# The closing residual of the MoE block and final layer norm: a GpSimd-built residual tensor reusing the `emb` storage, with its handshake to VectorE

A Trainium2 kernel in raw Bass, reviewed for correctness before it was run.

## The reference

~~~python
import numpy as np
import jax
import jax.numpy as jnp
def _softmax(x, axis=-1):
    return jax.nn.softmax(x, axis=axis)
def _gelu(x):
    return jax.nn.gelu(x, approximate=True)
def _silu(x):
    return jax.nn.silu(x)
def _sigmoid(x):
    return jax.nn.sigmoid(x)
def _layernorm(x, axis=-1, eps=1e-05):
    m = jnp.mean(x, axis=axis, keepdims=True)
    v = jnp.var(x, axis=axis, keepdims=True)
    return (x - m) / jnp.sqrt(v + eps)
def _scatter_add(tgt, idx, src, axis=0):
    return tgt.at[idx].add(src)
def _segment_sum(src, seg, n):
    return jax.ops.segment_sum(src, seg, n)
kernel_name = 'mk_vit_tower_postln_d1_tok_img256_r4_991035'
def setup_inputs(seed: int=0):
    np.random.seed(seed)
    _w = jnp.asarray
    def _rec_inputs():
        import jax
        import jax.numpy as jnp
        _rk = jax.random.key(seed)
        x = -0.000222058 + 0.999998 * jax.random.normal(jax.random.fold_in(_rk, 1), (16, 3, 128, 128), jnp.float32)
        return x
    x = _rec_inputs()
    def _L0_tok_setup():
        import jax, jax.numpy as jnp
        import numpy as np
        P = 16
        NUM_HEADS = 8
        WINDOW = 64
        def _layer_norm(x, w, b, eps=1e-05):
            mu = jnp.mean(x, axis=-1, keepdims=True)
            var = jnp.var(x, axis=-1, keepdims=True)
            return (x - mu) * jax.lax.rsqrt(var + eps) * w + b
        def _sinusoidal_pe(num_patches, num_features, dtype):
            pos = jnp.arange(num_patches, dtype=jnp.float32)[:, None]
            i = jnp.arange(0, num_features, 2, dtype=jnp.float32)
            div = jnp.exp(-jnp.log(10000.0) * i / num_features)
            ang = pos * div
            pe = jnp.stack([jnp.sin(ang), jnp.cos(ang)], axis=-1).reshape(num_patches, num_features)
            return pe.astype(dtype)
        def _ffn(x, w1, b1, w2, b2):
            h = jax.nn.gelu(jnp.einsum('bnd,hd->bnh', x, w1) + b1)
            return jnp.einsum('bnh,dh->bnd', h, w2) + b2
        def _windowed_attention(x, qkv_w, qkv_b, proj_w, proj_b):
            B, N, D = x.shape
            hd = D // NUM_HEADS
            qkv = jnp.einsum('bnd,ed->bne', x, qkv_w) + qkv_b
            qkv = qkv.reshape(B, N, 3, NUM_HEADS, hd)
            q, k, v = (qkv[:, :, 0], qkv[:, :, 1], qkv[:, :, 2])
            nw = N // WINDOW
            q = q.reshape(B, nw, WINDOW, NUM_HEADS, hd).transpose(0, 3, 1, 2, 4)
            k = k.reshape(B, nw, WINDOW, NUM_HEADS, hd).transpose(0, 3, 1, 2, 4)
            v = v.reshape(B, nw, WINDOW, NUM_HEADS, hd).transpose(0, 3, 1, 2, 4)
            scale = 1.0 / jnp.sqrt(jnp.asarray(hd, x.dtype))
            scores = jnp.einsum('bhwqd,bhwkd->bhwqk', q, k) * scale
            attn = jax.nn.softmax(scores, axis=-1)
            out = jnp.einsum('bhwqk,bhwkd->bhwqd', attn, v)
            out = out.transpose(0, 2, 3, 1, 4).reshape(B, N, D)
            return jnp.einsum('bnd,ed->bne', out, proj_w) + proj_b
        key = jax.random.key(seed)
        ks = jax.random.split(key, 8)
        D, HF = (64, 256)
        s = lambda fan: 1.0 / np.sqrt(fan)
        return {'x': jax.random.normal(ks[0], (32, 3, 128, 128), jnp.float32), 'conv_w': jax.random.normal(ks[1], (D, 3, P, P), jnp.float32) * s(3 * P * P), 'conv_b': jnp.zeros((D,), jnp.float32), 'ln_w': jnp.ones((D,), jnp.float32), 'ln_b': jnp.zeros((D,), jnp.float32), 'qkv_w': jax.random.normal(ks[2], (3 * D, D), jnp.float32) * s(D), 'qkv_b': jnp.zeros((3 * D,), jnp.float32), 'proj_w': jax.random.normal(ks[3], (D, D), jnp.float32) * s(D), 'proj_b': jnp.zeros((D,), jnp.float32), 'ff_w1': jax.random.normal(ks[4], (HF, D), jnp.float32) * s(D), 'ff_b1': jnp.zeros((HF,), jnp.float32), 'ff_w2': jax.random.normal(ks[5], (D, HF), jnp.float32) * s(HF), 'ff_b2': jnp.zeros((D,), jnp.float32)}
    _L0_tok_all = _L0_tok_setup()
    _L0_tok_in = {k: v for k, v in _L0_tok_all.items() if k in ('conv_w', 'conv_b', 'ln_w', 'ln_b', 'qkv_w', 'qkv_b', 'proj_w', 'proj_b', 'ff_w1', 'ff_b1', 'ff_w2', 'ff_b2')}
    del _L0_tok_all
    def _L0_attn_setup():
        import jax, jax.numpy as jnp
        import numpy as np
        import math
        EMBED_DIM = 64
        SEQ_LEN = 1024
        BATCH = 4
        NUM_SCALES = (24.0, 720.0)
        key = jax.random.key(seed)
        ks = jax.random.split(key, 8)
        d = EMBED_DIM
        x = jax.random.normal(ks[0], (BATCH, SEQ_LEN, d), dtype=jnp.float32)
        s = 1.0 / math.sqrt(d)
        Wq = jax.random.uniform(ks[1], (d, d), jnp.float32, -s, s)
        bq = jax.random.uniform(ks[2], (d,), jnp.float32, -s, s)
        Wk = jax.random.uniform(ks[3], (d, d), jnp.float32, -s, s)
        bk = jax.random.uniform(ks[4], (d,), jnp.float32, -s, s)
        Wv = jax.random.uniform(ks[5], (d, d), jnp.float32, -s, s)
        bv = jax.random.uniform(ks[6], (d,), jnp.float32, -s, s)
        beta = jnp.ones((len(NUM_SCALES),), dtype=jnp.float32)
        return {'x': x, 'Wq': Wq, 'bq': bq, 'Wk': Wk, 'bk': bk, 'Wv': Wv, 'bv': bv, 'beta': beta}
    _L0_attn_all = _L0_attn_setup()
    _L0_attn_in = {k: v for k, v in _L0_attn_all.items() if k in ('Wq', 'bq', 'Wk', 'bk', 'Wv', 'bv', 'beta')}
    del _L0_attn_all
    def _L0_ffn_setup():
        import jax, jax.numpy as jnp
        import numpy as np
        B, T, C = (64, 96, 64)
        NH, NKV = (4, 2)
        HD = C // NH
        NREP = NH // NKV
        NE, TOPK = (8, 2)
        HID = int(8 / 3 * C)
        EPS_RMS = 1e-06
        def _rope_tables(t_len):
            inv_freq = 1.0 / 10000.0 ** (np.arange(0, HD, 2, dtype=np.float32) / HD)
            t = np.arange(t_len, dtype=np.float32)
            freqs = np.outer(t, inv_freq)
            emb = np.concatenate([freqs, freqs], axis=-1)
            return (jnp.asarray(np.cos(emb)), jnp.asarray(np.sin(emb)))
        def _rotate_half(x):
            h = x.shape[-1] // 2
            return jnp.concatenate([-x[..., h:], x[..., :h]], axis=-1)
        def _rmsnorm(v, w):
            return v * jax.lax.rsqrt(jnp.mean(v * v, axis=-1, keepdims=True) + EPS_RMS) * w
        key = jax.random.key(seed)
        ks = jax.random.split(key, 10)
        s = lambda k, shape: jax.random.normal(k, shape, jnp.float32) * 0.02
        return {'x': jax.random.normal(ks[0], (B, T, C), jnp.float32), 'ln1_w': jnp.ones((C,), jnp.float32), 'ln2_w': jnp.ones((C,), jnp.float32), 'wq': s(ks[1], (NH * HD, C)), 'wk': s(ks[2], (NKV * HD, C)), 'wv': s(ks[3], (NKV * HD, C)), 'wo': s(ks[4], (C, C)), 'router_w': s(ks[5], (NE, C)), 'w1': s(ks[6], (NE, HID, C)), 'w2': s(ks[7], (NE, C, HID)), 'w3': s(ks[8], (NE, HID, C))}
    _L0_ffn_all = _L0_ffn_setup()
    _L0_ffn_in = {k: v for k, v in _L0_ffn_all.items() if k in ('ln1_w', 'ln2_w', 'wq', 'wk', 'wv', 'wo', 'router_w', 'w1', 'w2', 'w3')}
    del _L0_ffn_all
    return {'x': x, 'L0_tok_conv_w': _L0_tok_in['conv_w'], 'L0_tok_conv_b': _L0_tok_in['conv_b'], 'L0_tok_ln_w': _L0_tok_in['ln_w'], 'L0_tok_ln_b': _L0_tok_in['ln_b'], 'L0_tok_qkv_w': _L0_tok_in['qkv_w'], 'L0_tok_qkv_b': _L0_tok_in['qkv_b'], 'L0_tok_proj_w': _L0_tok_in['proj_w'], 'L0_tok_proj_b': _L0_tok_in['proj_b'], 'L0_tok_ff_w1': _L0_tok_in['ff_w1'], 'L0_tok_ff_b1': _L0_tok_in['ff_b1'], 'L0_tok_ff_w2': _L0_tok_in['ff_w2'], 'L0_tok_ff_b2': _L0_tok_in['ff_b2'], 'L0_attn_Wq': _L0_attn_in['Wq'], 'L0_attn_bq': _L0_attn_in['bq'], 'L0_attn_Wk': _L0_attn_in['Wk'], 'L0_attn_bk': _L0_attn_in['bk'], 'L0_attn_Wv': _L0_attn_in['Wv'], 'L0_attn_bv': _L0_attn_in['bv'], 'L0_attn_beta': _L0_attn_in['beta'], 'L0_ffn_ln1_w': _L0_ffn_in['ln1_w'], 'L0_ffn_ln2_w': _L0_ffn_in['ln2_w'], 'L0_ffn_wq': _L0_ffn_in['wq'], 'L0_ffn_wk': _L0_ffn_in['wk'], 'L0_ffn_wv': _L0_ffn_in['wv'], 'L0_ffn_wo': _L0_ffn_in['wo'], 'L0_ffn_router_w': _L0_ffn_in['router_w'], 'L0_ffn_w1': _L0_ffn_in['w1'], 'L0_ffn_w2': _L0_ffn_in['w2'], 'L0_ffn_w3': _L0_ffn_in['w3']}
def reference(x, L0_tok_conv_w, L0_tok_conv_b, L0_tok_ln_w, L0_tok_ln_b, L0_tok_qkv_w, L0_tok_qkv_b, L0_tok_proj_w, L0_tok_proj_b, L0_tok_ff_w1, L0_tok_ff_b1, L0_tok_ff_w2, L0_tok_ff_b2, L0_attn_Wq, L0_attn_bq, L0_attn_Wk, L0_attn_bk, L0_attn_Wv, L0_attn_bv, L0_attn_beta, L0_ffn_ln1_w, L0_ffn_ln2_w, L0_ffn_wq, L0_ffn_wk, L0_ffn_wv, L0_ffn_wo, L0_ffn_router_w, L0_ffn_w1, L0_ffn_w2, L0_ffn_w3):
    import jax
    import jax.numpy as jnp
    def _L0_tok_ref(x, conv_w, conv_b, ln_w, ln_b, qkv_w, qkv_b, proj_w, proj_b, ff_w1, ff_b1, ff_w2, ff_b2):
        import jax, jax.numpy as jnp
        import numpy as np
        P = 16
        NUM_HEADS = 8
        WINDOW = 64
        def _layer_norm(x, w, b, eps=1e-05):
            mu = jnp.mean(x, axis=-1, keepdims=True)
            var = jnp.var(x, axis=-1, keepdims=True)
            return (x - mu) * jax.lax.rsqrt(var + eps) * w + b
        def _sinusoidal_pe(num_patches, num_features, dtype):
            pos = jnp.arange(num_patches, dtype=jnp.float32)[:, None]
            i = jnp.arange(0, num_features, 2, dtype=jnp.float32)
            div = jnp.exp(-jnp.log(10000.0) * i / num_features)
            ang = pos * div
            pe = jnp.stack([jnp.sin(ang), jnp.cos(ang)], axis=-1).reshape(num_patches, num_features)
            return pe.astype(dtype)
        def _ffn(x, w1, b1, w2, b2):
            h = jax.nn.gelu(jnp.einsum('bnd,hd->bnh', x, w1) + b1)
            return jnp.einsum('bnh,dh->bnd', h, w2) + b2
        def _windowed_attention(x, qkv_w, qkv_b, proj_w, proj_b):
            B, N, D = x.shape
            hd = D // NUM_HEADS
            qkv = jnp.einsum('bnd,ed->bne', x, qkv_w) + qkv_b
            qkv = qkv.reshape(B, N, 3, NUM_HEADS, hd)
            q, k, v = (qkv[:, :, 0], qkv[:, :, 1], qkv[:, :, 2])
            nw = N // WINDOW
            q = q.reshape(B, nw, WINDOW, NUM_HEADS, hd).transpose(0, 3, 1, 2, 4)
            k = k.reshape(B, nw, WINDOW, NUM_HEADS, hd).transpose(0, 3, 1, 2, 4)
            v = v.reshape(B, nw, WINDOW, NUM_HEADS, hd).transpose(0, 3, 1, 2, 4)
            scale = 1.0 / jnp.sqrt(jnp.asarray(hd, x.dtype))
            scores = jnp.einsum('bhwqd,bhwkd->bhwqk', q, k) * scale
            attn = jax.nn.softmax(scores, axis=-1)
            out = jnp.einsum('bhwqk,bhwkd->bhwqd', attn, v)
            out = out.transpose(0, 2, 3, 1, 4).reshape(B, N, D)
            return jnp.einsum('bnd,ed->bne', out, proj_w) + proj_b
        B, C, H, W = x.shape
        D = conv_w.shape[0]
        nH, nW = (H // P, W // P)
        patches = x.reshape(B, C, nH, P, nW, P).transpose(0, 2, 4, 1, 3, 5).reshape(B, nH * nW, C * P * P)
        h = jnp.einsum('bnp,dp->bnd', patches, conv_w.reshape(D, -1)) + conv_b
        h = _layer_norm(h, ln_w, ln_b)
        h = h + _sinusoidal_pe(h.shape[1], D, h.dtype)
        identity = h
        h = _ffn(h, ff_w1, ff_b1, ff_w2, ff_b2)
        h = _windowed_attention(h, qkv_w, qkv_b, proj_w, proj_b)
        h = h + identity
        identity = h
        h = _ffn(h, ff_w1, ff_b1, ff_w2, ff_b2)
        return h + identity
    def _L0_attn_ref(x, Wq, bq, Wk, bk, Wv, bv, beta):
        import jax, jax.numpy as jnp
        import numpy as np
        import math
        EMBED_DIM = 64
        SEQ_LEN = 1024
        BATCH = 4
        NUM_SCALES = (24.0, 720.0)
        d = x.shape[-1]
        seq_len = x.shape[1]
        sqrt_d = jnp.asarray(math.sqrt(d), x.dtype)
        Q = jnp.einsum('bsd,ed->bse', x, Wq) + bq
        K = jnp.einsum('bsd,ed->bse', x, Wk) + bk
        V = jnp.einsum('bsd,ed->bse', x, Wv) + bv
        attn = jnp.einsum('bse,bte->bst', Q, K) / sqrt_d
        idx = jnp.arange(seq_len, dtype=jnp.float32)
        absdiff = jnp.abs(idx[:, None] - idx[None, :])
        two_pi = jnp.asarray(2.0 * math.pi, jnp.float32)
        bias = jnp.zeros((seq_len, seq_len), dtype=jnp.float32)
        for n, T in enumerate(NUM_SCALES):
            bias = bias + beta[n] * jnp.cos(two_pi * absdiff / T)
        scores = jax.nn.softmax(attn + bias[None, :, :], axis=-1)
        return jnp.einsum('bst,bte->bse', scores, V)
    def _L0_ffn_ref(x, ln1_w, ln2_w, wq, wk, wv, wo, router_w, w1, w2, w3):
        import jax, jax.numpy as jnp
        import numpy as np
        B, T, C = (64, 96, 64)
        NH, NKV = (4, 2)
        HD = C // NH
        NREP = NH // NKV
        NE, TOPK = (8, 2)
        HID = int(8 / 3 * C)
        EPS_RMS = 1e-06
        def _rope_tables(t_len):
            inv_freq = 1.0 / 10000.0 ** (np.arange(0, HD, 2, dtype=np.float32) / HD)
            t = np.arange(t_len, dtype=np.float32)
            freqs = np.outer(t, inv_freq)
            emb = np.concatenate([freqs, freqs], axis=-1)
            return (jnp.asarray(np.cos(emb)), jnp.asarray(np.sin(emb)))
        def _rotate_half(x):
            h = x.shape[-1] // 2
            return jnp.concatenate([-x[..., h:], x[..., :h]], axis=-1)
        def _rmsnorm(v, w):
            return v * jax.lax.rsqrt(jnp.mean(v * v, axis=-1, keepdims=True) + EPS_RMS) * w
        Bx, Tx, Cx = x.shape
        h = _rmsnorm(x, ln1_w)
        q = (h @ wq.T).reshape(Bx, Tx, NH, HD).transpose(0, 2, 1, 3)
        k = (h @ wk.T).reshape(Bx, Tx, NKV, HD).transpose(0, 2, 1, 3)
        v = (h @ wv.T).reshape(Bx, Tx, NKV, HD).transpose(0, 2, 1, 3)
        cos, sin = _rope_tables(Tx)
        cos, sin = (cos[None, None], sin[None, None])
        q = q * cos + _rotate_half(q) * sin
        k = k * cos + _rotate_half(k) * sin
        k = jnp.repeat(k, NREP, axis=1)
        v = jnp.repeat(v, NREP, axis=1)
        scores = jnp.einsum('bhtd,bhsd->bhts', q, k) / jnp.sqrt(jnp.float32(HD))
        causal = jnp.tril(jnp.ones((Tx, Tx), dtype=bool))
        scores = jnp.where(causal[None, None], scores, jnp.float32(-1e+30))
        att = jax.nn.softmax(scores, axis=-1)
        y = jnp.einsum('bhts,bhsd->bhtd', att, v).transpose(0, 2, 1, 3).reshape(Bx, Tx, Cx)
        x = x + y @ wo.T
        flat = _rmsnorm(x, ln2_w).reshape(-1, Cx)
        probs = jax.nn.softmax(flat @ router_w.T, axis=-1)
        tp, ti = jax.lax.top_k(probs, TOPK)
        tp = tp / (jnp.sum(tp, axis=-1, keepdims=True) + 1e-09)
        weights = jnp.sum(tp[..., None] * jax.nn.one_hot(ti, NE, dtype=flat.dtype), axis=1)
        out = jnp.zeros_like(flat)
        for e in range(NE):
            hh = jax.nn.silu(flat @ w1[e].T) * (flat @ w3[e].T)
            out = out + weights[:, e:e + 1] * (hh @ w2[e].T)
        return x + out.reshape(Bx, Tx, Cx)
    h = _L0_tok_ref(x, L0_tok_conv_w, L0_tok_conv_b, L0_tok_ln_w, L0_tok_ln_b, L0_tok_qkv_w, L0_tok_qkv_b, L0_tok_proj_w, L0_tok_proj_b, L0_tok_ff_w1, L0_tok_ff_b1, L0_tok_ff_w2, L0_tok_ff_b2)
    h = _layernorm(h + _L0_attn_ref(h, L0_attn_Wq, L0_attn_bq, L0_attn_Wk, L0_attn_bk, L0_attn_Wv, L0_attn_bv, L0_attn_beta), axis=-1)
    h = _layernorm(h + _L0_ffn_ref(h, L0_ffn_ln1_w, L0_ffn_ln2_w, L0_ffn_wq, L0_ffn_wk, L0_ffn_wv, L0_ffn_wo, L0_ffn_router_w, L0_ffn_w1, L0_ffn_w2, L0_ffn_w3), axis=-1)
    return h
_drawn_inputs = setup_inputs
def setup_inputs(seed=0):
    import zlib
    import numpy as np
    out = dict(_drawn_inputs(seed))
    spreads = {'L0_tok_conv_b': (0.0, 0.1),
     'L0_tok_ln_w': (1.0, 0.2),
     'L0_tok_ln_b': (0.0, 0.1),
     'L0_tok_qkv_b': (0.0, 0.1),
     'L0_tok_proj_b': (0.0, 0.1),
     'L0_tok_ff_b1': (0.0, 0.1),
     'L0_tok_ff_b2': (0.0, 0.1),
     'L0_attn_beta': (1.0, 0.6),
     'L0_ffn_ln1_w': (1.0, 0.6),
     'L0_ffn_ln2_w': (1.0, 0.6)}
    factors = {'L0_attn_bq': 8.0,
     'L0_attn_bk': 8.0,
     'L0_ffn_wq': 8.0,
     'L0_ffn_wk': 8.0,
     'L0_ffn_wv': 6.651,
     'L0_ffn_wo': 6.716,
     'L0_ffn_router_w': 8.0,
     'L0_ffn_w1': 8.0,
     'L0_ffn_w2': 8.0,
     'L0_ffn_w3': 8.0}
    for name, (base, spread) in spreads.items():
        noise = np.random.default_rng([zlib.crc32(name.encode()), seed]).standard_normal(out[name].shape)
        drawn = base * np.exp(spread * noise) if base else spread * noise
        out[name] = jnp.asarray(drawn.astype(out[name].dtype))
    for name, factor in factors.items():
        out[name] = (out[name] * factor).astype(out[name].dtype)
    return out
~~~

## The kernel before

This version gave wrong values:

~~~text
output 0 (16, 64, 64): relative error 2.536e-01 (under 2e-2 is asked for); farthest at (2, 32, 41): -1.7598776817321777 for -0.3915497660636902
~~~

Parts that the change does not touch are left out, as marked.

~~~python
from contextlib import ExitStack
import concourse.bass as bass
from concourse import mybir
ALU = mybir.AluOpType
ACT = mybir.ActivationFunctionType
AX = mybir.AxisListType.X
F32 = mybir.dt.float32
F32R = mybir.dt.float32r
BF16 = mybir.dt.bfloat16
P = 128
B, C, IMG, PATCH = 16, 3, 128, 16
GRID = IMG // PATCH
N = GRID * GRID
D = 64
HALF = 64
COLS = B * N * D // P
HC = COLS // 2
KCH = C * PATCH * PATCH // P
W8 = B // 2
HEADS, HD = 8, 8
FF = 256
FH, FHD, FKV = 4, 16, 2
NE, HID = 8, 170
REST = HID - P
PER = P // REST
RESTS = [list(range(e, min(e + PER, NE))) for e in range(0, NE, PER)]
CH = NE + len(RESTS)
DOWN = NE * D + NE * D
EPS = 1e-5
EPS_RMS = 1e-6
PACK_A = dict(ident=P, conv=KCH * D, conv_b=D, pos=N, ln_w=1, ln_b=1)
PACK_B = dict(ff1=FF, ff1_b=2, ff2=2 * D, ff2_b=1, wq=P, wk=P, wv=P, proj=P, bq=1, bk=1, bv=1, bp=1,
              head_mask=HEADS)
PACK_C = dict(aq=P, ak=P, av=P, abq=1, abk=1, abv=D, beta=2, cosines=2 * N,
              fq=P, fq_turned=P, fk=P, fk_turned=P, fv=2 * FKV * FHD, fo=P, router=NE, rope_cos=N, rope_sin=N,
              causal=FH * N, fhead_mask=FH, rank=NE, ln1=1, ln2=1)
PACK_D = dict(up=2 * CH * P)
PACK_E = dict(down=DOWN)
# ... lines 39 to 47 left out
def build(nc, x, pack_a, pack_b, pack_c, pack_d, pack_e, out):
    with ExitStack() as ctx:
        def sb(name, shape, dt=F32):
            return ctx.enter_context(nc.sbuf_tensor(name, shape, dt))
        made = {}
        def sem(name):
            if name not in made:
                made[name] = ctx.enter_context(nc.semaphore(name))
            return made[name]
        PS = ctx.enter_context(nc.psum_tensor("PS", [P, 8, 512], F32))
        A = sb("pack_a_sb", [P, width(PACK_A)])
# ... lines 59 to 61 left out
        up_hi = sb("up_hi", [P, 2 * CH * P], F32R)
        up_lo = sb("up_lo", [P, 2 * CH * P], F32R)
        down_w = sb("down_w", [P, DOWN])
        def a(name):
            return A[:, columns(PACK_A, name)]
        def b(name):
            return Bp[:, columns(PACK_B, name)]
        def c(name):
            return Cp[:, columns(PACK_C, name)]
        shared_x = sb("shared_x", [P, KCH * 1024])
        shared_p = sb("shared_p", [P, 4 * COLS])
        shared_f = sb("shared_f", [P, 4 * COLS])
        VO1 = 2 * W8 * 4 * P
        shared_h = sb("shared_h", [P, max(VO1 + W8 * HEADS * N, CH * 2 * COLS)])
        x_sb = shared_x[:, :].rearrange("q (k c) -> q k c", k=KCH)
        patches = shared_p[:, :].rearrange("q (k c) -> q k c", k=2)
        x_patches = shared_f[:, :].rearrange("q (k c) -> q k c", k=2)
        emb = sb("emb", [P, COLS])
        centred = sb("centred", [P, COLS])
        squares = sb("squares", [P, COLS])
        normed = sb("normed", [P, COLS])
        sums = sb("sums", [P, 8])
        sq_sums = sb("sq_sums", [P, 8])
        var = sb("var", [P, 8])
        rstd = sb("rstd", [P, 8])
        spare = sb("spare", [P, 1])
        minus_half = sb("minus_half", [P, 8])
        pos_b = sb("pos_b", [P, N])
        proj_bias = sb("proj_bias", [P, 1])
        h0 = sb("h0", [P, COLS])
        hidden = shared_f[:, :].rearrange("q (m s c) -> q m s c", m=2, s=2)
        f1 = sb("f1", [P, COLS])
        h2 = sb("h2", [P, COLS])
        h3 = sb("h3", [P, COLS])
        q_diag = sb("q_diag", [P, W8, 2, N])
        kf = sb("kf", [P, COLS])
        vo = shared_h[:, 0:VO1].rearrange("q (p t c d) -> q p t c d", p=2, t=W8, c=4)
        k_heads = shared_h[:, VO1:VO1 + W8 * HEADS * N].rearrange("q (w h n) -> q w h n", w=W8, h=HEADS)
        top = sb("top", [P, 2, HEADS])
        shifted = sb("shifted", [P, 2, COLS])
        probs = sb("probs", [P, 2, COLS])
        recip = sb("recip", [HALF, 2, COLS])
        attended = sb("attended", [P, COLS])
        bias = sb("bias", [P, N])
        q2_diag = sb("q2_diag", [P, W8, 2, N])
        k2 = sb("k2", [P, COLS])
        v2 = sb("v2", [P, W8, D + 1])
        s2 = sb("s2", [P, COLS])
        s2_top = sb("s2_top", [P, W8])
        s2_shift = sb("s2_shift", [P, COLS])
        p2 = sb("p2", [P, 4, P])
        r2 = sb("r2", [P, W8])
        o2 = attended
        sum2 = h2
        h4 = sb("h4", [P, COLS])
        h4n = emb
        h4f = h0
        rope = shared_f[:, :].rearrange("q (k c) -> q k c", k=4)
        kr = sb("kr", [P, COLS])
        q3_diag = sb("q3_diag", [P, W8, 2, N])
        VO3 = 2 * W8 * FKV * P
        vo3 = shared_x[:, 0:VO3].rearrange("q (p t c d) -> q p t c d", p=2, t=W8, c=FKV)
        k3_heads = shared_x[:, VO3:VO3 + W8 * FH * N].rearrange("q (w h n) -> q w h n", w=W8, h=FH)
        causal_bf = sb("causal_bf", [P, FH * N], BF16)
        ident_bf = sb("ident_bf", [P, P], BF16)
        attended3 = attended
        h5 = f1
        h5n = normed
        parts = q_diag
        xf = sb("xf", [P, 2, COLS], F32R)
        router_s = sb("router_s", [P, NE])
        router_hi = sb("router_hi", [P, NE], F32R)
        router_lo = sb("router_lo", [P, NE], F32R)
        gate = shared_p[:, 0:2 * COLS].rearrange("q (k c) -> q k c", k=2)
        hh = shared_h[:, 0:CH * 2 * COLS].rearrange("q (c s t) -> q c s t", c=CH, s=2)
        small = {k: sb("r_" + k, [P, 8, NE]) for k in
                 ("shift", "exp", "prob", "same1", "rank1", "one1", "prob2", "same2", "rank2", "one2",
                  "part1", "part2", "both", "weights")}
        few = {k: sb("r_" + k, [P, 8]) for k in
               ("top", "sum", "rsum", "first", "first_rank", "second", "second_rank", "total", "total_eps", "rtotal")}
        weighted = shared_p[:, 2 * COLS:].rearrange("q (k e d) -> q k e d", k=2, e=NE)
        mixed = s2[:, :].rearrange("q (u s d) -> q u s d", u=4, s=2)
        h6 = s2_shift[:, :].rearrange("q (u s d) -> q u s d", u=4, s=2)
        out_sb = k2[:, :].rearrange("q (s u d) -> q s u d", s=2, u=4)
        def tiles(t):
            return t[:, :].rearrange("q (t d) -> q t d", d=D)
        def half(t, g):
            return t[:, g * HC:(g + 1) * HC]
        def diagonal(t, h2, p, g, chunks, step, wide, ones):
            row = t.shape[1]
            per = chunks * P
            return bass.AP(t, (HALF * h2) * row + p * W8 * per + g * 4 * per + h2 * wide + ones * D,
                           [[row, HALF], [per, 4], [step, chunks], [1, wide]])
        def vo_part(h2, p, g, ones=0):
            return diagonal(shared_h, h2, p, g, 4, P + 2 * HD, HD, ones)
        def vo3_part(h2, p, g, ones=0):
            return diagonal(shared_x, h2, p, g, FKV, P + 2 * FHD, FHD, ones)
        block = ctx.enter_context(nc.Block())
        @block.sync
        def _(sp):
            def load_x(k):
                ch, ph = k // 2, k % 2
                rows = x[:, ch].rearrange("b (i r) w -> b i (r w)", i=GRID)[:, :, ph * 1024:(ph + 1) * 1024]
                sp.dma_start(x_sb[:, k, :], rows).then_inc(sem(f"x_loaded{k}"), 16)
            sp.dma_start(A[:, :], pack_a).then_inc(sem("pack_a_loaded"), 16)
            for k in range(KCH):
                load_x(k)
            sp.dma_start(Bp[:, :], pack_b).then_inc(sem("pack_b_loaded"), 16)
            sp.dma_start(up_w[:, :], pack_d).then_inc(sem("up_w_loaded"), 16)
            sp.dma_start(Cp[:, :], pack_c).then_inc(sem("pack_c_loaded"), 16)
            sp.dma_start(down_w[:, :], pack_e).then_inc(sem("down_w_loaded"), 16)
            for s in range(2):
                sp.wait_ge(sem("out_normed"), s + 1)
                dst = out.rearrange("(s u p) n d -> s u (p n) d", s=2, p=2)[s].rearrange("u q d -> q u d")
                sp.dma_start(dst, out_sb[:, s]).then_inc(sem("stored"), 16)
            sp.wait_ge(sem("stored"), 32)
        @block.tensor
        def _(pe):
            mm, tp = nc.tensor.matmul, nc.tensor.transpose
            ident = a("ident")
            def conv_transposes(k):
                pe.wait_ge(sem("x_grouped"), k + 1)
                if k >= 2:
                    pe.wait_ge(sem("patches_copied_act"), k - 1)
                    pe.wait_ge(sem("patches_copied_dve"), k - 1)
                for j in range(GRID):
                    t = tp(PS[:, 2 * (k % 2) + j // 4, (j % 4) * P:(j % 4 + 1) * P], x_patches[:, k % 2, j * P:(j + 1) * P], ident)
                    if j % 4 == 3:
                        t.then_inc(sem("patches_turned"), 1)
            def conv_products(k):
                pe.wait_ge(sem("patches_copied_act"), k + 1)
                pe.wait_ge(sem("patches_copied_dve"), k + 1)
                w = a("conv")[:, k * D:(k + 1) * D]
                for j in range(GRID):
                    m = mm(PS[:, 4, j * D:(j + 1) * D], patches[:, k % 2, j * P:(j + 1) * P], w,
# ... lines 197 to 422 left out
        def _(act):
# ... lines 424 to 486 left out
            squares_of("ln1", centred)
            squares_of("rms1", h4)
            for g in range(2):
                act.wait_ge(sem("h4_turned"), g + 1)
# ... lines 491 to 508 left out
            for i in range(4):
# ... lines 510 to 512 left out
                f(probs[:, i % 2, :], PS[:, 2 + 4 * (i % 2), :], ACT.Exp, scale=scale3).then_inc(sem("att3_probs"), 1)
            squares_of("rms2", h5)
            act.wait_ge(sem("parts_turned"), 1)
            f(xf[:, 0, :], PS[:, 1, :], ACT.Copy).then_inc(sem("xf_ready"), 1)
            act.wait_ge(sem("logits_read"), 1)
            f(small["exp"][:, :, :], small["shift"][:, :, :], ACT.Exp).then_inc(sem("router_exp"), 1)
            for n in range(2 * CH):
                act.wait_ge(sem("up_mm"), 2 * n + 1)
                if n >= 2:
                    act.wait_ge(sem("hh_ready"), n - 1)
                f(gate[:, n % 2, :], PS[:, 3 + 3 * (n % 2), :], ACT.Silu).then_inc(sem("gated"), 1)
            for s in range(2):
                act.wait_ge(sem("lnf_centred"), s + 1)
                f(half(squares, s), half(centred, s), ACT.Square).then_inc(sem("lnf_squared"), 1)
        @block.gpsimd
        def _(pool):
            g_ = nc.gpsimd
            g_.memset(minus_half[:, :], -0.5).then_inc(sem("minus_half_made"), 1)
            g_.memset(q_diag[:, :, :, :], 0.0)
            g_.memset(q2_diag[:, :, :, :], 0.0)
            g_.memset(q3_diag[:, :, :, :], 0.0)
            g_.memset(v2[:, :, D:D + 1], 1.0).then_inc(sem("zeros_made"), 1)
            g_.memset(vo[:, :, :, :, :], 0.0).then_inc(sem("vo_zero"), 1)
            for n in range(8):
                pool.wait_ge(sem("vo_zero"), n + 1)
                g_.memset(vo_part(n // 4, n // 2 % 2, n % 2, ones=1), 1.0).then_inc(sem("vo_zero"), 1)
            pool.wait_ge(sem("vo_zero"), 9)
            g_.memset(spare[:, 0:1], 0.0).then_inc(sem("vo_made"), 1)
            def powers(name):
                for g in range(2):
                    pool.wait_ge(sem(name + "_var"), g + 1)
                    g_.tensor_tensor(rstd[:, 4 * g:4 * g + 4], var[:, 4 * g:4 * g + 4],
                                     minus_half[:, 4 * g:4 * g + 4], ALU.pow).then_inc(sem(name + "_rstd"), 1)
            pool.wait_ge(sem("minus_half_made"), 1)
            powers("ln0")
            pool.wait_ge(sem("conv_summed"), KCH)
            g_.memset(vo3[:, :, :, :, :], 0.0).then_inc(sem("vo3_zero"), 1)
            for n in range(8):
                pool.wait_ge(sem("vo3_zero"), n + 1)
                g_.memset(vo3_part(n // 4, n // 2 % 2, n % 2, ones=1), 1.0).then_inc(sem("vo3_zero"), 1)
            pool.wait_ge(sem("vo3_zero"), 9)
            g_.memset(spare[:, 0:1], 0.0).then_inc(sem("vo3_made"), 1)
            pool.wait_ge(sem("pack_c_loaded"), 16)
            g_.tensor_scalar(router_s[:, :], c("router"), c("ln2"), None, ALU.mult).then_inc(sem("router_s"), 1)
            pool.wait_ge(sem("router_s"), 1)
            g_.tensor_copy(router_hi[:, :], router_s[:, :]).then_inc(sem("router_h"), 1)
            pool.wait_ge(sem("router_h"), 1)
            g_.tensor_tensor(router_lo[:, :], router_s[:, :], router_hi[:, :].bitcast(F32),
                             ALU.subtract).then_inc(sem("router_made"), 1)
            g_.tensor_copy(causal_bf[:, :], c("causal")).then_inc(sem("causal_made"), 1)
            g_.tensor_copy(ident_bf[:, :], a("ident")).then_inc(sem("ident_bf_made"), 1)
            pool.wait_ge(sem("up_w_loaded"), 16)
            g_.tensor_scalar(up_w[:, :], up_w[:, :], c("ln2"), None, ALU.mult).then_inc(sem("up_scaled"), 1)
            pool.wait_ge(sem("up_scaled"), 1)
            g_.tensor_copy(up_hi[:, :], up_w[:, :]).then_inc(sem("up_h"), 1)
            pool.wait_ge(sem("up_h"), 1)
            g_.tensor_tensor(up_lo[:, :], up_w[:, :], up_hi[:, :].bitcast(F32), ALU.subtract).then_inc(sem("up_split"), 1)
            powers("ln1")
            powers("rms1")
            for g in range(2):
                pool.wait_ge(sem("rope_q"), g + 1)
                for s in range(2):
                    r = slice(HALF * s, HALF * s + HALF)
                    cols = slice(g * HC, (g + 1) * HC)
                    if g or s:
                        pool.wait_ge(sem("q3_ready"), 2 * g + s)
                    g_.tensor_tensor(q3_diag[r, 4 * g:4 * g + 4, s, :],
                                     rope[r, 0, cols].rearrange("q (w n) -> q w n", n=N),
                                     rope[r, 1, cols].rearrange("q (w n) -> q w n", n=N), ALU.add)\
                        .then_inc(sem("q3_ready"), 1)
            pool.wait_ge(sem("q3_ready"), 4)
            powers("rms2")
            powers("lnf")
        @block.vector
        def _(ve):
            v = nc.vector
            def centre(name, src):
                for g in range(2):
                    ve.wait_ge(sem(name + "_in"), g + 1)
                    v.reduce_sum(sums[:, 4 * g:4 * g + 4], tiles(src)[:, 4 * g:4 * g + 4], AX).then_inc(sem(name + "_sum"), 1)
                for g in range(2):
                    ts = slice(4 * g, 4 * g + 4)
                    ve.wait_ge(sem(name + "_sum"), g + 1)
                    v.scalar_tensor_tensor(out=tiles(centred)[:, ts], in0=sums[:, ts].unsqueeze(2).to_broadcast([P, 4, D]),
                                           scalar=-1.0 / D, in1=tiles(src)[:, ts], op0=ALU.mult, op1=ALU.add)\
                        .then_inc(sem(name + "_centred"), 1)
            def normalise(name, src, dst, eps):
                for g in range(2):
                    ve.wait_ge(sem(name + "_squared"), g + 1)
                    v.reduce_sum(sq_sums[:, 4 * g:4 * g + 4], tiles(squares)[:, 4 * g:4 * g + 4], AX)\
                        .then_inc(sem(name + "_sq_sum"), 1)
                for g in range(2):
                    ts = slice(4 * g, 4 * g + 4)
                    ve.wait_ge(sem(name + "_sq_sum"), g + 1)
                    v.tensor_scalar(var[:, ts], sq_sums[:, ts], 1.0 / D, eps, ALU.mult, ALU.add).then_inc(sem(name + "_var"), 1)
                for g in range(2):
                    ts = slice(4 * g, 4 * g + 4)
                    ve.wait_ge(sem(name + "_rstd"), g + 1)
                    v.tensor_tensor(dst(g), tiles(src)[:, ts], rstd[:, ts].unsqueeze(2).to_broadcast([P, 4, D]),
                                    ALU.mult).then_inc(sem(name + "_normed"), 1)
            def group(k):
                ve.wait_ge(sem(f"x_loaded{k}"), 16)
                if k >= 2:
                    ve.wait_ge(sem("patches_turned"), 2 * k - 2)
                v.tensor_copy(x_patches[:, k % 2, :].rearrange("q (j r w) -> q j r w", j=GRID, r=8),
                              x_sb[:, k, :].rearrange("q (r j w) -> q j r w", r=8, j=GRID)).then_inc(sem("x_grouped"), 1)
            group(0)
            for k in range(KCH):
                if k + 1 < KCH:
                    group(k + 1)
                ve.wait_ge(sem("patches_turned"), 2 * k + 2)
                if k >= 2:
                    ve.wait_ge(sem("conv_summed"), k - 1)
                v.tensor_copy(patches[:, k % 2, 512:1024], PS[:, 2 * (k % 2) + 1, :]).then_inc(sem("patches_copied_dve"), 1)
            ve.wait_ge(sem("pack_a_loaded"), 16)
            v.tensor_scalar(pos_b[:, :], a("pos"), a("ln_b"), None, ALU.add).then_inc(sem("pos_b_made"), 1)
            ve.wait_ge(sem("conv_summed"), KCH)
            for g in range(2):
                v.tensor_tensor(tiles(emb)[:, 4 * g:4 * g + 4], PS[:, 4, g * HC:(g + 1) * HC].rearrange("q (j d) -> q j d", d=D),
                                a("conv_b").unsqueeze(1).to_broadcast([P, 4, D]), ALU.add).then_inc(sem("ln0_in"), 1)
            centre("ln0", emb)
            normalise("ln0", centred, lambda g: tiles(normed)[:, 4 * g:4 * g + 4], EPS)
            ve.wait_ge(sem("pack_b_loaded"), 16)
            ve.wait_ge(sem("proj_bv"), 1)
            v.tensor_tensor(proj_bias[:, :], PS[:, 6, 0:1], b("bp"), ALU.add).then_inc(sem("proj_bias_made"), 1)
            ve.wait_ge(sem("emb_turned"), 1)
            ve.wait_ge(sem("pos_b_made"), 1)
            turned = PS[:, 5, :].rearrange("q (j w i) -> q w i j", j=GRID, w=W8)
            grid = pos_b[:, :].rearrange("q (i j) -> q i j", j=GRID)
            for w in range(W8):
                t = v.scalar_tensor_tensor(out=h0[:, w * N:(w + 1) * N].rearrange("q (i j) -> q i j", j=GRID),
                                           in0=turned[:, w], scalar=a("ln_w"), in1=grid, op0=ALU.mult, op1=ALU.add)
                if w % 4 == 3:
                    t.then_inc(sem("ffn1_in"), 1)
            ve.wait_ge(sem("zeros_made"), 1)
            for g in range(2):
                ws = slice(4 * g, 4 * g + 4)
                cols = slice(g * HC, (g + 1) * HC)
                ve.wait_ge(sem("q1_mm"), g + 1)
                v.tensor_scalar(q_diag[0:HALF, ws, 0, :], PS[0:HALF, 2 * g, 0:HC].rearrange("q (w n) -> q w n", n=N),
                                b("bq")[0:HALF], None, ALU.add).then_inc(sem("q1_dve"), 1)
                ve.wait_ge(sem("k1_mm"), g + 1)
                v.tensor_scalar(half(kf, g), PS[:, 2 * g + 1, 0:HC], b("bk"), None, ALU.add).then_inc(sem("kf_ready"), 1)
                ve.wait_ge(sem("kf_ready"), g + 1)
                for h in range(5):
# ... lines 658 to 692 left out
            for g in range(2):
                ve.wait_ge(sem("proj_mm"), g + 1)
                v.scalar_tensor_tensor(out=half(h2, g), in0=PS[:, 2 + g, 0:HC], scalar=proj_bias[:, 0:1],
                                       in1=half(h0, g), op0=ALU.add, op1=ALU.add).then_inc(sem("ffn2_in"), 1)
            ve.wait_ge(sem("pack_c_loaded"), 16)
            v.tensor_scalar(bias[:, :], c("cosines")[:, N:2 * N], c("beta")[:, 1:2], None, ALU.mult).then_inc(sem("bias_part"), 1)
            ve.wait_ge(sem("bias_part"), 1)
            v.scalar_tensor_tensor(out=bias[:, :], in0=c("cosines")[:, 0:N], scalar=c("beta")[:, 0:1], in1=bias[:, :],
                                   op0=ALU.mult, op1=ALU.add).then_inc(sem("bias_made"), 1)
            for g in range(2):
                ve.wait_ge(sem("ffn2_down"), g + 1)
                v.scalar_tensor_tensor(out=half(h3, g), in0=PS[:, 6 + g, 0:HC], scalar=b("ff2_b"),
                                       in1=half(h2, g), op0=ALU.add, op1=ALU.add).then_inc(sem("h3_ready"), 1)
            for g in range(2):
                cols = slice(g * HC, (g + 1) * HC)
                ve.wait_ge(sem("k2_mm"), g + 1)
                v.tensor_scalar(half(k2, g), PS[:, 4 * g + 1, 0:HC], c("abk"), None, ALU.add).then_inc(sem("k2_dve"), 1)
                ve.wait_ge(sem("v2_mm"), g + 1)
                v.tensor_tensor(v2[:, 4 * g:4 * g + 4, 0:D], PS[:, 4 * g + 2, 0:HC].rearrange("q (t d) -> q t d", d=D),
                                c("abv").unsqueeze(1).to_broadcast([P, 4, D]), ALU.add).then_inc(sem("v2_ready"), 1)
            ve.wait_ge(sem("bias_made"), 1)
            for g in range(2):
                ts = slice(4 * g, 4 * g + 4)
                ve.wait_ge(sem("att2_scores"), g + 1)
                v.scalar_tensor_tensor(out=tiles(s2)[:, ts], in0=PS[:, 4 * g, 0:HC].rearrange("q (w n) -> q w n", n=N),
                                       scalar=float(D) ** -0.5, in1=bias[:, :].unsqueeze(1).to_broadcast([P, 4, N]),
                                       op0=ALU.mult, op1=ALU.add).then_inc(sem("att2_biased"), 1)
            for g in range(2):
                ts = slice(4 * g, 4 * g + 4)
# ... lines 722 to 738 left out
            for g in range(2):
                ve.wait_ge(sem("h3_turned"), g + 1)
                ve.wait_ge(sem("o2_ready"), g + 1)
                v.tensor_tensor(half(sum2, g), PS[:, 4 * g + 3, 0:HC], half(o2, g), ALU.add).then_inc(sem("ln1_in"), 1)
            centre("ln1", sum2)
            normalise("ln1", centred, lambda g: tiles(h4)[:, 4 * g:4 * g + 4], EPS)
            for g in range(2):
                ve.wait_ge(sem("ln1_normed"), g + 1)
                v.tensor_copy(sums[:, g:g + 1], h4[:, g * HC:g * HC + 1]).then_inc(sem("rms1_centred"), 1)
            normalise("rms1", h4, lambda g: tiles(h4n)[:, 4 * g:4 * g + 4], EPS_RMS)
            cos = c("rope_cos").unsqueeze(1).to_broadcast([P, 4, N])
            sin = c("rope_sin").unsqueeze(1).to_broadcast([P, 4, N])
            for g in range(2):
# ... lines 752 to 761 left out
                ve.wait_ge(sem("rope_k"), g + 1)
                v.tensor_tensor(half(kr, g), rope[:, 2, cols], rope[:, 3, cols], ALU.add).then_inc(sem("kr_ready"), 1)
            for i in range(4):
                shift("att3", (0, 4, 1, 5)[i], i)
            divide("att3", 3, 0, attended3)
            divide("att3", 7, 1, attended3)
            for g in range(2):
                ve.wait_ge(sem("fo_mm"), g + 1)
                v.tensor_tensor(half(h5, g), PS[:, 4 * g, 0:HC], half(h4, g), ALU.add).then_inc(sem("rms2_centred"), 1)
            normalise("rms2", h5, lambda g: tiles(h5n)[:, 4 * g:4 * g + 4], EPS_RMS)
            for g in range(2):
                ts = slice(4 * g, 4 * g + 4)
# ... lines 774 to 778 left out
                v.tensor_tensor(parts[:, ts, 1, :], tiles(h5n)[:, ts], parts[:, ts, 0, :], ALU.subtract)\
                    .then_inc(sem("parts_ready"), 1)
            ve.wait_ge(sem("parts_turned"), 1)
            v.tensor_copy(xf[:, 1, :], PS[:, 5, :]).then_inc(sem("xf_ready"), 1)
            def spread(name):
                return few[name][:, :].unsqueeze(2).to_broadcast([P, 8, NE])
            rank = c("rank").unsqueeze(1).to_broadcast([P, 8, NE])
            logits = PS[:, 2, 0:8 * NE].rearrange("q (t e) -> q t e", e=NE)
            routed = sem("router_step")
            ve.wait_ge(sem("logits_mm"), 1)
            v.reduce_max(few["top"][:, :], logits, AX).then_inc(routed, 1)
            ve.wait_ge(routed, 1)
            v.tensor_tensor(small["shift"][:, :, :], logits, spread("top"), ALU.subtract).then_inc(sem("logits_read"), 1)
            def top_of(dst, src):
                return lambda: v.reduce_max(few[dst][:, :], small[src][:, :, :], AX)
            def pair(dst, x0, x1, op):
                return lambda: v.tensor_tensor(small[dst][:, :, :], small[x0][:, :, :], x1, op)
            def few_pair(dst, x0, x1, op):
                return lambda: v.tensor_tensor(few[dst][:, :], few[x0][:, :], few[x1][:, :], op)
            router_steps = [
                lambda: v.reduce_sum(few["sum"][:, :], small["exp"][:, :, :], AX),
                lambda: v.reciprocal(few["rsum"][:, :], few["sum"][:, :]),
                pair("prob", "exp", spread("rsum"), ALU.mult),
                top_of("first", "prob"),
                pair("same1", "prob", spread("first"), ALU.is_equal),
                pair("rank1", "same1", rank, ALU.mult),
                top_of("first_rank", "rank1"),
                pair("one1", "rank1", spread("first_rank"), ALU.is_equal),
                lambda: v.scalar_tensor_tensor(out=small["prob2"][:, :, :], in0=small["one1"][:, :, :], scalar=-2.0,
                                               in1=small["prob"][:, :, :], op0=ALU.mult, op1=ALU.add),
                top_of("second", "prob2"),
                pair("same2", "prob2", spread("second"), ALU.is_equal),
                pair("rank2", "same2", rank, ALU.mult),
                top_of("second_rank", "rank2"),
                pair("one2", "rank2", spread("second_rank"), ALU.is_equal),
                pair("part1", "one1", spread("first"), ALU.mult),
                pair("part2", "one2", spread("second"), ALU.mult),
                pair("both", "part1", small["part2"][:, :, :], ALU.add),
                few_pair("total", "first", "second", ALU.add),
                lambda: v.tensor_scalar(few["total_eps"][:, :], few["total"][:, :], 1e-9, None, ALU.add),
                lambda: v.reciprocal(few["rtotal"][:, :], few["total_eps"][:, :]),
                pair("weights", "both", spread("rtotal"), ALU.mult),
            ]
            for n in range(2 * CH):
                s, ch = n // CH, n % CH
                ve.wait_ge(sem("gated"), n + 1)
                ve.wait_ge(sem("up_mm"), 2 * n + 2)
                v.tensor_tensor(hh[:, ch, s, :], PS[:, 4 + 3 * (n % 2), :], gate[:, n % 2, :], ALU.mult)\
                    .then_inc(sem("hh_ready"), 1)
                if n < len(router_steps):
                    if n == 0:
                        ve.wait_ge(sem("router_exp"), 1)
                    else:
                        ve.wait_ge(routed, n + 1)
                    router_steps[n]().then_inc(routed, 1)
            ve.wait_ge(routed, len(router_steps) + 1)
            for s in range(2):
                for u in range(4):
                    n = 4 * s + u
                    ve.wait_ge(sem("down_mm"), n + 1)
                    v.tensor_tensor(weighted[:, n % 2], PS[:, (0, 1, 5, 2)[n % 4], :].rearrange("q (e d) -> q e d", d=D),
                                    small["weights"][:, 2 * u + s, :].unsqueeze(2).to_broadcast([P, NE, D]), ALU.mult)\
                        .then_inc(sem("tile_weighted"), 1)
                    ve.wait_ge(sem("tile_weighted"), n + 1)
                    v.reduce_sum(mixed[:, u, s, :], weighted[:, n % 2].rearrange("q e d -> q d e"), AX)\
                        .then_inc(sem("tile_mixed"), 1)
                ts = slice(4 * s, 4 * s + 4)
                h5u = h5[:, :].rearrange("q (u s d) -> q u s d", s=2, d=D)
                ve.wait_ge(sem("tile_mixed"), 4 * s + 4)
                v.tensor_tensor(h6[:, :, s, :], mixed[:, :, s, :], h5u[:, :, s, :], ALU.add).then_inc(sem("h6_ready"), 1)
                ve.wait_ge(sem("h6_ready"), s + 1)
                v.reduce_sum(sums[:, ts], h6[:, :, s, :], AX).then_inc(sem("lnf_sum"), 1)
                ve.wait_ge(sem("lnf_sum"), s + 1)
                v.scalar_tensor_tensor(out=tiles(centred)[:, ts], in0=sums[:, ts].unsqueeze(2).to_broadcast([P, 4, D]),
                                       scalar=-1.0 / D, in1=h6[:, :, s, :], op0=ALU.mult, op1=ALU.add)\
                    .then_inc(sem("lnf_centred"), 1)
                ve.wait_ge(sem("lnf_squared"), s + 1)
                v.reduce_sum(sq_sums[:, ts], tiles(squares)[:, ts], AX).then_inc(sem("lnf_sq_sum"), 1)
                ve.wait_ge(sem("lnf_sq_sum"), s + 1)
                v.tensor_scalar(var[:, ts], sq_sums[:, ts], 1.0 / D, EPS, ALU.mult, ALU.add).then_inc(sem("lnf_var"), 1)
                ve.wait_ge(sem("lnf_rstd"), s + 1)
                v.tensor_tensor(out_sb[:, s], tiles(centred)[:, ts], rstd[:, ts].unsqueeze(2).to_broadcast([P, 4, D]),
                                ALU.mult).then_inc(sem("out_normed"), 1)
def layouts(np, t):
    def w(name):
        return np.asarray(t[name])
    def both(m):
        return np.concatenate([m, m], axis=0)
    def diag(m):
        n = m.shape[1]
        z = np.zeros((P, 2 * n), np.float32)
        z[:D, :n] = m
        z[D:, n:] = m
        return z
    def col(vec):
        return both(vec.reshape(D, 1))
    def row(vec):
        return np.broadcast_to(vec.reshape(1, -1), (P, vec.size))
    def pack(names, parts):
        assert {k: v.shape[1] for k, v in parts.items()} == names, \
            {k: v.shape for k, v in parts.items() if v.shape[1] != names.get(k)}
        return np.ascontiguousarray(np.concatenate([parts[k] for k in names], axis=1))
    pos = np.arange(N, dtype=np.float32)[:, None]
    i = np.arange(0, D, 2, dtype=np.float32)
    ang = pos * np.exp(-np.log(np.float32(10000.0)) * i / np.float32(D)).astype(np.float32)
    pe = np.stack([np.sin(ang), np.cos(ang)], axis=-1).reshape(N, D).astype(np.float32)
    conv = w("L0_tok_conv_w").reshape(D, KCH, P).transpose(2, 1, 0).reshape(P, KCH * D)
    pack_a = pack(PACK_A, dict(
        ident=np.eye(P, dtype=np.float32), conv=conv, conv_b=row(w("L0_tok_conv_b")), pos=both(pe.T),
        ln_w=col(w("L0_tok_ln_w")), ln_b=col(w("L0_tok_ln_b"))))
    qkv, qkv_b = w("L0_tok_qkv_w"), w("L0_tok_qkv_b")
    feature = np.arange(P)[:, None] % D
    pack_b = pack(PACK_B, dict(
        ff1=both(w("L0_tok_ff_w1").T), ff1_b=w("L0_tok_ff_b1").reshape(2, P).T,
        ff2=w("L0_tok_ff_w2").T.reshape(2, P, D).transpose(1, 0, 2).reshape(P, 2 * D), ff2_b=col(w("L0_tok_ff_b2")),
        wq=diag(qkv[0:D].T), wk=diag(qkv[D:2 * D].T), wv=diag(qkv[2 * D:].T), proj=diag(w("L0_tok_proj_w").T),
        bq=col(qkv_b[0:D]), bk=col(qkv_b[D:2 * D]), bv=col(qkv_b[2 * D:]), bp=col(w("L0_tok_proj_b")),
        head_mask=(feature // HD == np.arange(HEADS)[None, :]).astype(np.float32)))
    n = np.arange(N, dtype=np.float32)
    dist = np.abs(n[:, None] - n[None, :])
    two_pi = np.float32(2.0 * np.pi)
    cosines = np.concatenate([np.cos(two_pi * dist / np.float32(period)) for period in (24.0, 720.0)], axis=1)
    inv_freq = 1.0 / 10000.0 ** (np.arange(0, FHD, 2, dtype=np.float32) / FHD)
    freqs = np.outer(n, inv_freq)
    emb = np.concatenate([freqs, freqs], axis=-1)
    cos, sin = np.cos(emb).T.astype(np.float32), np.sin(emb).T.astype(np.float32)
    sign = np.where(np.arange(FHD) < FHD // 2, -1.0, 1.0)[:, None].astype(np.float32)
    turned = (np.arange(FHD) + FHD // 2) % FHD
    wq = w("L0_ffn_wq").reshape(FH, FHD, D)
    wk = w("L0_ffn_wk").reshape(FKV, FHD, D)[[h // (FH // FKV) for h in range(FH)]]
    causal = np.where(n[:, None] >= n[None, :], 0.0, -1e30).astype(np.float32)
    pack_c = pack(PACK_C, dict(
        aq=diag(w("L0_attn_Wq").T), ak=diag(w("L0_attn_Wk").T), av=diag(w("L0_attn_Wv").T),
        abq=col(w("L0_attn_bq")), abk=col(w("L0_attn_bk")), abv=row(w("L0_attn_bv")), beta=row(w("L0_attn_beta")),
        cosines=both(cosines.astype(np.float32)),
        fq=diag(wq.reshape(D, D).T), fq_turned=diag(wq[:, turned].reshape(D, D).T),
        fk=diag(wk.reshape(D, D).T), fk_turned=diag(wk[:, turned].reshape(D, D).T),
        fv=diag(w("L0_ffn_wv").T), fo=diag(w("L0_ffn_wo").T), router=both(w("L0_ffn_router_w").T),
        rope_cos=both(np.tile(cos, (FH, 1))), rope_sin=both(np.tile(sign * sin, (FH, 1))),
        causal=both(np.tile(causal, (1, FH))),
# ... lines 919 to 934 left out
def kernel(**inputs):
# ... lines 936 to 940 left out
    for name, arr in layouts(np, inputs).items():
        arrays[name + "_dram"] = arr
        args.append(nc.dram_tensor(name + "_dram", arr.shape, mybir.dt.from_np(arr.dtype), kind="ExternalInput").ap())
    args.append(nc.dram_tensor("out_dram", (B, N, D), F32, kind="ExternalOutput").ap())
# ... lines 945 to 948 left out
~~~

## The change

The reference ends with `_layernorm(h + _L0_ffn_ref(...))`, and `_L0_ffn_ref` already returns its own input plus attention plus experts. The block's input `h4` therefore enters the last norm twice, once inside `h5` and once from outside. GpSimd, idle after the `rms2` powers, forms `h45 = h4 + h5` in the storage that `h4n` no longer needs. VectorE then adds `h45` in place of `h5` to the mixed expert output.

~~~diff
--- before.py
+++ after.py
@@ -125,8 +125,9 @@
         causal_bf = sb("causal_bf", [P, FH * N], BF16)
         ident_bf = sb("ident_bf", [P, P], BF16)
         attended3 = attended
         h5 = f1
+        h45 = emb
         h5n = normed
         parts = q_diag
         xf = sb("xf", [P, 2, COLS], F32R)
         router_s = sb("router_s", [P, NE])
@@ -581,8 +582,10 @@
                                      rope[r, 1, cols].rearrange("q (w n) -> q w n", n=N), ALU.add)\
                         .then_inc(sem("q3_ready"), 1)
             pool.wait_ge(sem("q3_ready"), 4)
             powers("rms2")
+            pool.wait_ge(sem("rms2_centred"), 2)
+            g_.tensor_tensor(h45[:, :], h4[:, :], h5[:, :], ALU.add).then_inc(sem("h45_ready"), 1)
             powers("lnf")
         @block.vector
         def _(ve):
             v = nc.vector
@@ -842,11 +845,12 @@
                     ve.wait_ge(sem("tile_weighted"), n + 1)
                     v.reduce_sum(mixed[:, u, s, :], weighted[:, n % 2].rearrange("q e d -> q d e"), AX)\
                         .then_inc(sem("tile_mixed"), 1)
                 ts = slice(4 * s, 4 * s + 4)
-                h5u = h5[:, :].rearrange("q (u s d) -> q u s d", s=2, d=D)
+                h45u = h45[:, :].rearrange("q (u s d) -> q u s d", s=2, d=D)
                 ve.wait_ge(sem("tile_mixed"), 4 * s + 4)
-                v.tensor_tensor(h6[:, :, s, :], mixed[:, :, s, :], h5u[:, :, s, :], ALU.add).then_inc(sem("h6_ready"), 1)
+                ve.wait_ge(sem("h45_ready"), 1)
+                v.tensor_tensor(h6[:, :, s, :], mixed[:, :, s, :], h45u[:, :, s, :], ALU.add).then_inc(sem("h6_ready"), 1)
                 ve.wait_ge(sem("h6_ready"), s + 1)
                 v.reduce_sum(sums[:, ts], h6[:, :, s, :], AX).then_inc(sem("lnf_sum"), 1)
                 ve.wait_ge(sem("lnf_sum"), s + 1)
                 v.scalar_tensor_tensor(out=tiles(centred)[:, ts], in0=sums[:, ts].unsqueeze(2).to_broadcast([P, 4, D]),
~~~

## The check

The check is the build for the chip, then a run in the instruction-level simulator with its race detector on. The run must end, and the outputs must be finite and agree with the reference within bounds. The ways it can end:

A. it passes
B. a data race: two accesses to the same memory (SBUF, PSUM or DRAM) that nothing orders, a PSUM bank conflict among them
C. a semaphore race: a wait that different increments can meet, or an increment or clear that is not ordered with a wait and can change what the wait sees
D. deadlock or hang: instructions wait on each other for ever, whether the build finds the cycle, the simulator stops, or the run times out
E. NaN or inf turns up in an output or on the way
F. wrong values: finite, but they differ from the reference by more than the check allows
G. a read of memory that was never written or still holds another tile's data, or an access out of bounds
H. the build refuses the kernel: no space, an operand or instruction that the hardware rules do not allow, or a check of the builder such as low-precision accumulation
I. the chip stops the program with an error

## The review, before the run

**What the sum should be.** `_L0_ffn_ref` returns `x + out` with `x = h4 + y @ wo.T`, which is `h5`. The outer line adds `h` again, so the last norm needs `h4 + h5 + out`. The old code gave `mixed + h5`. The new code gives `mixed + h45`, which matches.

**Does the missing term explain 0.2536?** A rough estimate takes variance 1 for `h4`, about 1.4 for attention and about 10 for the experts, given the factors of 8 and the spread norm weights.
- The old sum has variance near 12.4, the right sum near 15.4, and their product near 13.4.
- The cosine is about 0.97, so the relative error after normalising is about 0.25.
- This agrees with the report and leaves little room for a second large fault. A smaller one could still hide under it.

**Reuse of `emb` (least trusted place).** `h45`, `h4n` and `emb` are one tensor. The `ln0` uses of `emb` end long before.
- `normalise("rms1", h4, ... h4n ...)` writes it on VectorE, and TensorE should read it for the turn into `h4f`. Those TensorE lines are left out.
- The turn is signalled by `h4_turned`, which ScalarE waits on. The projections, attention and `fo_mm` follow from that copy.
- VectorE waits `fo_mm` for g+1 before writing each half of `h5` and incrementing `rms2_centred`. GpSimd waits `rms2_centred` for 2, so both halves of that chain precede its write.
- A reader of `h4n` later than `fo_mm` would break this. `h5n` is `normed`, and `parts` is `q_diag`, so nothing visible is such a reader.

**Inputs of the new add.** Both halves of `h5` are complete at `rms2_centred` 2, whose only visible increments are the two on VectorE. `h4` was written under `ln1_normed`, and VectorE itself waits on that before `rms1_centred`, so GpSimd inherits the order. `h4` has its own storage. `h5` is `f1`, and no later write to it is visible. ScalarE and VectorE may read `h5` or `h4` at the same time, which is only read against read.

**Output handshake.** `h45_ready` gets one increment, from the add itself. VectorE waits for 1 on each of its two trips, and nothing clears or lowers it. The single add covers all 512 columns, so both `s` slices are ready.

**Deadlock.** GpSimd's order is `powers("rms2")`, the add, then `powers("lnf")`.
- `rms2_centred` reaches 2 before VectorE enters `normalise("rms2", ...)`, so the new wait is already met when `powers("rms2")` returns.
- VectorE needs `h45_ready` before `h6`, and `lnf_var` comes only after `h6`. The add does not depend on any `lnf` event, so there is no cycle.

**Layout.** `half(h5, g)` is formed from `half(h4, g)`, so the two share one column order. `h45u` uses the same `q (u s d)` view as the old `h5u`, matching `mixed` and `h6` with tile 2u+s. The old error of only 0.25 also argues that the batch order of the store is right.

**Operand rules.** All three operands of the add are fp32 SBUF tensors, `[128, 512]`, starting at partition 0. GpSimd cannot reach PSUM, as the Trainium skill's "GPSIMD Engine Reference" says, and none is touched here. SBUF use is unchanged. There is one more semaphore. The visible names come to well over a hundred, under the 256 on the core, of which some are reserved, though the hidden ones are not counted.

**Numerics.** One fp32 add is harmless. The router path is unchanged: split operands, and ranks to break ties. Changing a token's experts would need a near-tie at fp32 error. One flipped token among 1024 would move the overall error by about 0.01.

**Uninitialised reads.** `h4` and `h5` are fully written over both halves before the add, and `h45` is fully written before the read.

Chances: A 91%, B 3%, C 0.5%, D 0.5%, E 0.5%, F 3%, G 0.5%, H 0.7%, I 0.3%.

Forecast: A

## The result

The version passed the check.

## Why

The pair of runs decides the main point. The version before gave a relative error of 2.536e-01, and the version after passes. The change adds `h45 = h4 + h5`, puts it into the last sum in place of `h5`, and adds the handshake around it. So the outer residual was missing: `_L0_ffn_ref` returns `x + out`, where its `x` is already the input plus attention, and the outer line adds `h` once more. `h4` must count twice.

**Storage of `h45`.** The riskiest step is `h45 = emb`, because `h4n = emb` is live earlier in the same pass.
- VectorE writes `h4n` in `normalise("rms1", ...)`. The visible code then hands over through `h4_turned` to ScalarE, and the attention chain leads on to `fo_mm`.
- VectorE waits for `fo_mm` before each half of `h5` and increments `rms2_centred` there.
- GpSimd's `pool.wait_ge(sem("rms2_centred"), 2)` therefore sits behind both halves of that chain.
- The TensorE lines that read `h4n` are left out. That no reader comes later rests on the pass with the race detector on.

**Inputs.** The same wait for 2 orders the add after both writes of `h5`. `h4` was finished under `ln1_normed`, which VectorE waited on long before. VectorE's normalisation may read `h5` at the same time as GpSimd, and these two reads of SBUF do not conflict. ScalarE's squares of `h5` are already done: `powers("rms2")` stands before the add and waits for `rms2_var` 2, which VectorE gives after its waits on `rms2_squared`. Writing the sum in place over `f1` would have raced with VectorE's read (not run).

**Reader.** One add covers all 512 columns and increments `h45_ready` once. Both trips of VectorE's `s` loop wait for 1. Without that wait, nothing visible would order GpSimd's write of `emb` against VectorE's read for `h6` on the first trip, which would be a data race (not run).

**Place in GpSimd's program.** The order is `powers("rms2")`, the add, `powers("lnf")`. In VectorE's code the wait on `h45_ready` stands before the increment of `lnf_var`. With the add moved below `powers("lnf")`, GpSimd would wait for `lnf_var` while VectorE waited for `h45_ready`, and neither could go on (not run). As written, `rms2_centred` is already 2 when `powers("rms2")` ends, since VectorE increments it before `normalise("rms2", ...)` gives `rms2_var`.

**Layout.** `h45u` has the same `q (u s d)` view as the removed `h5u`, and `h4` and `h5` share one column order because `half(h5, g)` is formed from `half(h4, g)`. A different view would have added the residual to the wrong tokens and given wrong values (not run).

**Operands.** The add is fp32, SBUF to SBUF, `[128, 512]`, and touches no PSUM, which GpSimd could not reach.

**What the evidence does not settle.** Whether the explicit wait on `rms2_centred` is needed is open: `rms2_var` already comes after it in VectorE's order, and no run leaves the wait out. The final error is not printed, so the margin below the bound is unknown.

## On a chip

The pass rests on the simulator, and no chip run is shown. The Trainium skill's "SBUF — State Buffer" says that a VectorE instruction with two SBUF inputs contends with a GpSimd instruction that reads SBUF, the one that starts second waiting for the first, so the new add may change timing there; the semaphores in the code, not timing, carry the order. How closely the chip matches the simulator in `ALU.pow`, the activation tables and the F32R products is not settled by anything shown.

## The review in hindsight

The forecast was right. The step that decided it was expanding the reference's last line, `h + _L0_ffn_ref(h, ...)`, and finding `h4` needed twice. The storage question was then traced through `fo_mm` and `rms2_centred`, with the hidden TensorE readers left to the run, and the cycle question was closed through the position of the add before `powers("lnf")`.

One flaw matters. The estimate that the missing term explains 0.2536 uses variances of "about 1.4 for attention and about 10 for the experts", and neither is worked out from the weights. With other values the cosine moves, so the close agreement of 0.25 with the report is weaker support than it sounds. The algebra of the reference, set against the old sum `mixed + h5`, proves the missing term; only the run shows that no second fault large enough to fail the check remained.

The semaphore total was also given as "well over a hundred" without a count, and the passing build settled that one. The remark that ScalarE may read `h5` during the add was wrong but harmless, since `powers("rms2")` already waits past the squares.

## What to carry to other kernels

When a block already returns its input plus its result and the caller adds the input again, expand the formula and count how many times each residual enters before reading any synchronisation. When a new value takes the storage of a dead one, follow the last reader of the old value to the semaphore that the new writer waits on. When an instruction is added to an in-order engine stream, check that it stands before any wait whose increment depends on its result.
